# A change to a kernel

A Trainium2 kernel in raw Bass. Each change is traced through the code before it is run; then its result is given, and at the end why.

## The inputs

From the reference program:

~~~python
kernel_name = 'mk_macaron_d2_jaxref_r8_0ed636'
~~~

The reference program's inputs, by name, type and shape:

~~~text
L0_attn_x: float32 [1, 2048, 128]
L0_attn_A_log: float32 [128, 16]
L0_attn_W_B: float32 [16, 128]
L0_attn_W_C: float32 [128, 16]
L0_attn_D_skip: float32 [128]
L0_attn_log_dt: float32 [128]
L0_attn_W_in: float32 [256, 128]
L0_attn_b_in: float32 [256]
L0_attn_W_out: float32 [128, 128]
L0_attn_b_out: float32 [128]
L0_attn_ln_g: float32 [128]
L0_attn_ln_b: float32 [128]
L0_ffn_router_w: float32 [128, 8]
L0_ffn_router_b: float32 [8]
L0_ffn_expert_w: float32 [8, 128, 128]
L0_ffn_expert_b: float32 [8, 128]
L1_attn_Wq: float32 [128, 128]
L1_attn_Wk: float32 [128, 128]
L1_attn_Wv: float32 [128, 128]
L1_attn_Wo: float32 [128, 128]
L1_ffn_w1_w: float32 [512, 128]
L1_ffn_w1_s: float32 [512]
L1_ffn_w2_w: float32 [512, 128]
L1_ffn_w2_s: float32 [512]
L1_ffn_h1_w: float32 [512, 512]
L1_ffn_h1_s: float32 [512]
L1_ffn_h2_w: float32 [512, 512]
L1_ffn_h2_s: float32 [512]
L1_ffn_w3_w: float32 [128, 512]
L1_ffn_w3_s: float32 [128]
~~~

## The kernel

This version passes the check below. Parts that the changes do not touch are left out, as marked.

~~~python
import math
from contextlib import ExitStack
import numpy as np
import concourse.bass as bass
from concourse import mybir
F32 = mybir.dt.float32
F32R = mybir.dt.float32r
BF16 = mybir.dt.bfloat16
I32 = mybir.dt.int32
ALU = mybir.AluOpType
ACT = mybir.ActivationFunctionType
AX = mybir.AxisListType
P = 128
T = 2048
D = 128
NT = T // P
CH = 512
NC = T // CH
TPC = CH // P
E = 8
S = 16
HID = 512
HB = HID // P
NH = 16
DK = D // NH
G = 4
NG = NH // G
STEPS = NC * NG
EPS = 1e-5
NEG = -1e30
SCALE = 1.0 / math.sqrt(DK)
LAG = 6
PARTS = 3
PAIRS = [(a, b) for a in range(PARTS) for b in range(PARTS)]
KR = len(PAIRS) * DK
LEAD = 0.45
MR = 2
QS, PR = 4, 8
COL = {}
for _name, _n in (("ln_g", 1), ("ln_b", 1), ("b_x", 1), ("b_z", 1), ("D_skip", 1), ("log_dt", 1),
                  ("w1_s", HB), ("w2_s", HB), ("h1_s", HB), ("h2_s", HB), ("w3_s", 1), ("A_log", S)):
    COL[_name] = (sum(n for _, n in COL.values()), _n)
NCOL = sum(n for _, n in COL.values())
ROW = {}
for _name, _n in (("router_b", E), ("expert_b", E * D), ("b_out", D), ("log_dt", D), ("A_log", S * D)):
    ROW[_name] = (sum(n for _, n in ROW.values()), _n)
NROW = sum(n for _, n in ROW.values())
BIAS_N = ROW["log_dt"][0]
BIAS_ROWS = (0, 64, 96)
EBIAS = len(BIAS_ROWS)
EB_LO, EB_N = ROW["expert_b"][0], E * D + D
ANY = tuple(range(8))
SCORE, VALUE, MAXES, SIDE = (0, 1, 2), 3, (4, 5, 6), (6, 7)
FGS = 4
LOADS = PARTS
Q = 4
J2 = 2 * NT
FW = {"w1": (0, HID), "w2": (HID, HID), "h1": (2 * HID, HB * HID), "h2": (2 * HID + HB * HID, HB * HID),
      "w3": (2 * HID + 2 * HB * HID, HB * D)}
NFW = 2 * HID + 2 * HB * HID + HB * D
NFC = NFW // CH
# ... lines 62 to 74 stand in the diff
        self.fg_slot, self.fg_before, self.fg_user, self.n_fg = {}, {}, {}, 0
        self.rt_before, self.rt_user = {}, None
        self.glu_place, self.n_glu = {}, 0
        self.mlp_before, self.mlp_user = {}, {}
        self.queue_before, self.queue_last, self.tile_number, self.tiles = {}, {}, {}, []
    def add(self, stage, *args, banks=()):
        key = (stage, *args)
        self.asked.append(key)
        self.pools[key] = banks
        if stage == "expert":
            slot = (args[1] % 2, args[2] % 2)
            self.half_before[args] = self.half_slot.get(slot)
            self.half_slot[slot] = args
        if stage in ("glu", "hid", "down"):
            self.fg_slot[key] = self.n_fg % FGS
            self.fg_before[key] = self.fg_user.get(self.n_fg % FGS)
            self.fg_user[self.n_fg % FGS] = key
            self.n_fg += 1
        if stage == "glu":
            self.glu_place[key] = self.n_glu
            self.glu_place[self.n_glu] = key
            self.n_glu += 1
        if stage == "enter":
            self.mlp_before[args] = self.mlp_user.get(args[1] % 2)
            self.mlp_user[args[1] % 2] = args
        if stage == "proj2" and args[2] == 0:
            self.rt_before[args[:2]], self.rt_user = self.rt_user, args[:2]
        if stage in ("max", "score", "value", "proj2", "loadq"):
            self.queue_before[key] = self.queue_last.get(stage)
            self.queue_last[stage] = key
# ... lines 105 to 110 stand in the diff
        self.kinds[kind] = self.kinds.get(kind, 0) + 1
        self.nth[engine][key] = self.kinds[kind]
    def settle(self):
        jobs, waiting, follow = [], {}, {}
        for key in self.asked:
            for engine, ns, after, *more in stage_jobs(self, *key):
                jobs.append((engine, key, ns, after, more[0] if more else 0, more[1] if len(more) > 1 else ()))
        number = {(engine, key): i for i, (engine, key, *_) in enumerate(jobs)}
        opens = [0.0] * len(jobs)
        for i, (engine, key, _, after, *_) in enumerate(jobs):
            waiting[i] = 0
            for one in after:
                if one in number:
                    waiting[i] += 1
                    follow.setdefault(one, []).append(i)
                else:
                    opens[i] = max(opens[i], self.ended[one])
        can = {engine: [] for engine in ENGINES}
        events = [(opens[i], i) for i in range(len(jobs)) if not waiting[i]]
        events.sort()
        left, now = len(jobs), min(self.idle_at.values())
        while left:
            while events and events[0][0] <= now:
                i = events.pop(0)[1]
                can[jobs[i][0]].append(i)
            moved = False
            for engine in ENGINES:
                if self.idle_at[engine] > now:
                    continue
                for i in sorted(can[engine]):
                    _, key, ns, _, lag, gives = jobs[i]
                    banks = []
                    for pool in self.pools[key] if engine == PE else ():
                        free = [b for b in pool if b not in banks and self.free_at[b] <= now]
                        if free:
# ... lines 146 to 151 stand in the diff
                        self.free_at[b] = math.inf
                    can[engine].remove(i)
                    self.put(engine, key)
                    left -= 1
                    self.idle_at[engine] = now + ns
                    end = now + ns + lag + HOP
                    self.ended[engine, key] = end
                    for ref in gives:
                        self.free_at[self.bank[ref][0]] = end
                    for j in follow.get((engine, key), ()):
                        waiting[j] -= 1
                        opens[j] = max(opens[j], end - HOP if jobs[j][0] == engine and not lag else end)
                        if waiting[j] == 0:
                            events.append((opens[j], j))
                            events.sort()
                    moved = True
                    break
            if not moved:
                times = [t for t in [*self.idle_at.values(), *self.free_at] if now < t < math.inf] + [t for t, _ in events[:1]]
                assert times, [(e, [jobs[i][1] for i in sorted(can[e])][:4]) for e in ENGINES] + [jobs[k][:2] for k, n in waiting.items() if n][:20]
                now = min(times)
        self.asked = []
    def run(self, segment):
        for stage, args, banks in segment:
            self.add(stage, *args, banks=banks)
    def wave(self, entries):
        turn = 0
        while any(turn < start + len(segments) for start, segments in entries):
            for start, segments in entries:
                if 0 <= turn - start < len(segments):
                    self.run(segments[turn - start])
# ... lines 183 to 191 stand in the diff
        which, c = a
        if stage == "stats":
            before = {"moe1": [("in", f"x{c}")], "outer": [(GPS, ("sum", 0, c, t)) for t in range(TPC)],
                      "moe2": [(DVE, ("ssmout", c))], "mlp1": [(GPS, ("sum", 1, c, t)) for t in range(TPC)],
                      "att": [(DVE, ("out", 0, c))], "mlp2": [(DVE, ("wo", c))]}[which]
            return [(DVE, 950, before)]
        if stage == "aggr":
            outer = which == "outer"
            return [(DVE, 900 if outer else 700, [(DVE, ("stats", which, c))]), (GPS, 1200 if outer else 1100, [(DVE, key)])]
        if stage == "apply":
            return [(DVE, 1250, [(GPS, ("aggr", "outer" if which == "inner" else which, c))])]
        layer = ("mlp1", "mlp2").index(which) if which[:3] == "mlp" else None
        free = ()
        if layer is not None:
            user = plan.mlp_before.get((layer, c), plan.mlp_user.get(c % 2))
            free = [(PE, ("down", *user))] if user else []
        return [(PE, 550, [(DVE, ("apply", which, c)), ("in", "first"), *free])]
    if stage in ("logits", "bias", "top", "shift", "rank", "best", "pick", "gate"):
        n = a
        return {"logits": lambda: [(SCA, 630, [(PE, ("turn", ("moe1", "moe2")[a[0]], a[1]))], 0, [("turn", ("moe1", "moe2")[a[0]], a[1], 0)]),
                                   (PE, 1400, [(SCA, key)])],
                "bias": lambda: [(DVE, 320, [(PE, ("logits", *n))], 0, [("logits", *n, 0)])],
                "top": lambda: [(DVE, 200, [(DVE, ("bias", *n))])],
                "shift": lambda: [(DVE, 200, [(DVE, ("top", *n))]), (SCA, 300, [(DVE, key)])],
                "rank": lambda: [(DVE, 200, [(DVE, ("shift", *n))])],
                "best": lambda: [(DVE, 450, [(DVE, ("rank", *n)), (SCA, ("shift", *n))])],
                "pick": lambda: [(DVE, 350, [(DVE, ("best", *n))])],
                "gate": lambda: [(DVE, 250, [(DVE, ("pick", *n))])]}[stage]()
    if stage == "expert":
        layer, c, t = a
        before = plan.half_before[a]
        return [(PE, 2180, [(SCA, ("logits", layer, c)), ("in", "experts")] + [(SCA, ("ebias", r)) for r in range(EBIAS)]),
                (SCA, 1500, [(PE, key), (DVE, ("gate", layer, c))] + ([(GPS, ("sum", *before))] if before else [])),
                (DVE, 690, [(SCA, key)])]
    if stage == "mix":
        return [(DVE, 690, [(DVE, ("expert", *a))], 0, [("expert", *a, 0), ("expert", *a, 1)]), (GPS, 980, [(SCA, ("expert", *a))])]
    if stage == "sum":
        return [(GPS, 1000, [(DVE, ("mix", *a)), (GPS, ("mix", *a))])]
    if stage == "residual":
        return [(GPS, 3300, [(DVE, ("apply", "inner", *a))])]
    if stage in ("affine", "proj", "zgate", "bscale", "mixc", "skip", "gated", "ssmout"):
        c, = a
        return {"affine": lambda: [(SCA, 630, [(PE, ("turn", "inner", c))], 0, [("turn", "inner", c, 0)])],
                "proj": lambda: [(PE, 1750, [(SCA, ("affine", c)), ("in", "ssm")]), (SCA, 630, [(PE, key)], 0, [("proj", c, 0)])],
                "zgate": lambda: [(DVE, 700, [(PE, ("proj", c))], 0, [("proj", c, 1)]), (SCA, 630, [(DVE, key)]), (PE, 1300, [(SCA, ("proj", c))])],
                "bscale": lambda: [(DVE, 1100, [(PE, ("zgate", c)), (SCA, ("zgate", c)), (SCA, ("rate_clip",))], 0, [("zgate", c, 0)])],
                                "mixc": lambda: [(PE, 900, [(SPQ, ("regroup",))])],
                "skip": lambda: [(DVE, 760, [(PE, ("mixc", c))], 0, [("mixc", c, 0)])],
                "gated": lambda: [(DVE, 760, [(DVE, ("skip", c)), (DVE, ("bscale", c))]), (PE, 1600, [(DVE, key)] + [(SCA, ("ebias", r)) for r in range(EBIAS)])],
                "ssmout": lambda: [(DVE, 700, [(PE, ("gated", c)), (GPS, ("residual", c))], 0, [("gated", c, 0)])]}[stage]()
    powers = [(SCA, ("powers", n)) for n in range(S // 2)]
    if stage == "ebias":
        r, = a
        return [(SCA, 1200, [(DVE, ("ebias", r - 1))] if r else [("in", "rows")])] + ([(DVE, 1400, [(SCA, key)])] if r + 1 < EBIAS else [])
    if stage == "powers":
        return [(SCA, 500, [(DVE, ("rate_clip",))])]
    if stage == "krow":
        return [(PE, 950, powers), (SCA, 500, [(PE, key)], 0, [key + (0,)])]
    if stage == "reload":
        return [(SPQ, 450, [(GPS, ("lowpart", *a))], 2500)]
    if stage == "lowpart":
        n, = a
        return [(SPQ, 450, [("in", "mlp")] + ([(SPQ, ("reload", n - 2))] if n >= 2 else []), 3000), (SCA, 630, [(SPQ, key)]),
                (GPS, 1300, [(SCA, key)] + ([(DVE, ("lowpart", n - 2))] if n >= 2 else [])), (DVE, 700, [(GPS, key)])]
    simple = {"decay_exp": lambda: [(SCA, 2200, [("in", "params")]), (DVE, 200, [(SCA, key)])],
# ... lines 257 to 259 left out
              "rate_clip": lambda: [(DVE, 150, [(DVE, ("rate",))]), (PE, 400, [(DVE, ("step_clip",))]), (SCA, 200, [(PE, key)], 0, [key + (0,)])],
              "decays": lambda: [(SCA, 2000, [(DVE, ("rate",))])],
              "skew": lambda: [(SPQ, 3000, [(SCA, ("krow", q)) for q in range(S * P // CH)], 3000), (GPS, 800, powers)],
# ... lines 263 to 265 left out
              "scan": lambda: [(DVE, 750, [(SCA, ("state",)), (GPS, ("skew",))])],
# ... lines 267 to 275 left out
def lows(layer, c, k):
    if k == 0:
        return [(GPS, ("keep", layer, c, o)) for o in range(HB - 1)] + [(DVE, ("keepv", layer, c))]
    return [(DVE, ("hid", layer, c, k, o)) for o in range(HB)]
def fg_given(before):
# ... lines 281 to 286 left out
    return [(GPS, ("keep", *before[1:]))] if before[3] < HB - 1 else [(DVE, ("keepv", *before[1:3]))]
def late_jobs(plan, key, *a):
    stage = key[0]
    behind = [(PE, plan.queue_before[key])] if plan.queue_before.get(key) else []
    if stage == "enter":
        turned = ("turn", ("mlp1", "mlp2")[a[0]], a[1])
        return [(SCA, 640, [("phase", 0), (PE, turned)]), (DVE, 720, [(SCA, key)], 0, [turned + (0,)])]
# ... lines 294 to 305 left out
    if stage in ("keep", "keepv"):
        layer, c, ob = (*a, HB - 1)[:3]
        made = (SCA, 640, [(DVE, ("glu", layer, c, ob))] + ([("phase", 2)] if layer else []))
        return [made, (GPS, 1300, [(SCA, key)]) if stage == "keep" else (DVE, 720, [(SCA, key)])]
# ... lines 310 to 312 left out
    if stage == "xcopy":
        return [(SCA, 640, [(PE, ("turn", "att", *a))], 0, [("turn", "att", *a, 0)])]
    if stage == "rope":
        return [(SPQ, 900, [("phase", 0)] + ([(DVE, ("proj2", a[0], 1, 1))] if a[0] >= 0 else []), 4000)]
    if stage == "ones":
        return [(SPQ, 400, [("phase", 0 if a[0] < NC // 2 else 1)], 2000)]
    if stage == "proj2":
        c, what, k = a
        before = plan.rt_before[c, what]
        return [(PE, 880, [(SCA, ("xcopy", c)), *behind]),
                (DVE, 720, [(PE, key), (SPQ, ("rope", c - 2))] + ([(GPS, ("rsplit", *before))] if before else []), 0, [key + (0,)])]
    if stage == "rsum":
        c, what = a
        return [(GPS, 1300, [(DVE, ("proj2", *a, 0)), (DVE, ("proj2", *a, 1))]),
                (SCA, 640, [(GPS, key)] + ([(SPQ, ("rsplit", c - 1, what))] if c else []))]
    if stage == "rest":
        return [(GPS, 1300, [(SCA, ("rsum", *a))])]
    if stage == "rsplit":
        return [(SCA, 640, [(GPS, ("rest", *a))]), (GPS, 1300, [(SCA, key)]), (SPQ, 400, [(GPS, key)], 3000)]
    if stage == "loadk":
        c, = a
        landed = [(GPS, ("rows", NG * (c - 1)))] if c >= 2 else []
        return [(SPQ, LOADS * 450, [(SPQ, ("rsplit", c, 1)), ("phase", 0 if c < NC // 2 else 1), *landed], 10000)]
    if stage == "loadq":
        s, = a
        free = [(PE, ("value", s - QS, TPC * ((s - QS) // NG + 1) - 1))] if s >= QS else []
        return [(SPQ, LOADS * 450, [(SPQ, ("rsplit", s // NG, 0)), ("phase", 0 if s % QS < QS // 2 else 1)] + free, 3500)]
# ... lines 340 to 349 left out
    if stage == "rows":
        s, = a
        return [(PE, 450, [(DVE, ("tops", s))]), (DVE, 450, [(PE, key)] + ([(GPS, ("rows", s - 2))] if s >= 2 else []), 0, [key + (0,)]),
                (GPS, 1100, [(DVE, key)], 1800)]
    if stage == "score":
# ... lines 355 to 357 left out
        free = [(PE, ("value", *plan.tiles[tile - PR // G]))] if tile >= PR // G else [("phase", 1)]
        return [(PE, 4 + 0.42 * n + (59 if k >= TPC * c else 0), [(GPS, ("rows", s)), *behind] + [(SPQ, ("ones", q)) for q in range(c + 1)]),
                (SCA, 0.845 * n + 169, [(PE, key)] + free, 0, [key + (0,)])]
# ... lines 361 to 364 left out
        after = [(DVE, ("evict", s - 1))] if s and not k else []
        return [(PE, 55 + 1.86 * n, [(SCA, ("score", s, k, hh)) for hh in range(G)] + [(SCA, ("val", k // TPC)), *behind, *after])]
    if stage == "evict":
        s, = a
        return [(DVE, 690, [("phase", 1), (PE, ("value", s, TPC * (s // NG + 1) - 1))] + ([(PE, ("finish", s - 1))] if s else []))]
    if stage == "finish":
        s, = a
        c, g = divmod(s, NG)
        free = [(PE, ("ctx", c - 1))] if g == 0 and c else []
        return [(PE, 600, [(DVE, ("evict", s)), *free]), (DVE, 700, [(PE, key)], 0, [key + (0,)])]
    if stage == "ctx":
        c, = a
        free = [(PE, ("wo", c - 1))] if c else []
        return [(PE, 600, [(DVE, ("finish", NG * c + g)) for g in range(NG)] + free), (SCA, 640, [(PE, key)], 0, [key + (0,)])]
# ... lines 379 to 382 left out
def moe_steps(layer, c):
# ... lines 384 to 386 left out
    steps += [[("turn", (which, c), (ANY,))], one("logits", (ANY,)), [], one("bias"), one("top"), one("shift"),
              one("rank"), one("best"), one("pick")]
    for t in range(TPC):
        part = lambda stage, banks=(): [(stage, (layer, c, t), banks)]
        steps += [(one("gate") if t == 0 else []) + part("expert", (ANY, ANY)), part("mix"), part("sum")]
    return steps
def front_steps(c):
    one = lambda stage, banks=(): [(stage, (c,), banks)]
    steps = norm_steps("outer", c)[:2] + [[], [("apply", ("inner", c), ())], one("residual")]
    return steps + [[("turn", ("inner", c), (ANY,))], one("affine"), one("proj", (ANY, ANY)), one("zgate", (ANY,)), one("bscale")]
# ... lines 397 to 399 left out
def param_steps():
    one = lambda stage, args=(), banks=(): [(stage, args, banks)]
    steps = [one("decay_exp"), one("step_exp"), one("step_clip"), one("rate")]
    steps += [one("rate_clip", (), (ANY,)) + one("powers", (0,))] + [one("powers", (n,)) for n in range(1, S // 2)]
    steps += [one("decays")] + [one("krow", (q,), (ANY,)) for q in range(S * P // CH)]
# ... lines 405 to 413 left out
def mlp_steps(layer, c, pool, pool_in=ANY):
    part = lambda stage, *n, banks=(): [(stage, (layer, c, *n), banks)]
    which = ("mlp1", "mlp2")[layer]
    steps = norm_steps(which, c) + [[("turn", (which, c), (pool_in,))] + part("enter")]
    for ob in range(HB):
# ... lines 419 to 421 left out
        steps.append(seg + (part("keepv") if ob == HB - 1 else []))
# ... lines 423 to 426 left out
def prepare_steps(c, pool):
# ... lines 428 to 430 left out
    steps += [[("turn", ("att", c), (pool,))] + one("xcopy")]
# ... lines 432 to 447 left out
def make_plan():
# ... lines 449 to 453 left out
    plan.wave([(LAG * c, tail_steps(c) + moe_steps(1, c) + ([next(mlp[c]) for _ in range(MLP_IN - 1)] if c < 2 else [])) for c in range(NC)])
# ... lines 455 to 486 left out
    def go(steps, c, n, beside, per_step):
        for _ in range(n):
# ... lines 489 to 491 left out
            if c >= NC - 2:
                for _ in range(per_step):
                    next(beside, None)
    def mlps(steps, beside, per_step):
        for first in range(0, NC, 2):
# ... lines 497 to 499 left out
            ahead = [c for _ in range(MLP_IN) for c in (first + 2, first + 3)] if first + 2 < NC else []
            for c in cs:
                for _ in range(HB):
# ... lines 503 to 510 left out
        for _ in beside:
# ... lines 512 to 524 left out
    for s in range(STEPS):
# ... lines 526 to 529 left out
        if s == STEPS - 2:
            jobs = (next(mlp[q]) for _ in range(MLP_IN) for q in (0, 1))
# ... lines 532 to 558 left out
def build(nc, dram, out):
    plan = make_plan()
    nt, nv, na, ng, ns = (plan.nth[engine] for engine in (PE, DVE, SCA, GPS, SPQ))
    place = plan.bank
# ... lines 563 to 568 left out
    with ExitStack() as ctx:
        filled = [ctx.enter_context(nc.semaphore(f"filled{b}")) for b in range(8)]
        read = [ctx.enter_context(nc.semaphore(f"read{b}")) for b in range(8)]
        signals = ("x_in0 x_in1 x_in2 x_in3 ld_first ld_experts ld_rows ld_params ld_cols ld_idx ld_ssm ld_att ld_raw0 ld_raw1 fw_in0 fw_in1 k_out k_in y_rows regrouped "
                   "k_ones0 k_ones1 k_ones2 k_ones3 rope0 rope1 krows0 krows1 krows2 krows3 kparts0 kparts1 kparts2 kparts3 "
                   "qparts0 qparts1 qparts2 qparts3 qrows0 qrows1 qrows2 qrows3 mrows0 mrows1 mrows2 mrows3 y_out "
                   "constants cleared phase stat aggr var rstd xn topped shifted exped ranked best denom hot rdenom gates first_c last_c "
# ... lines 576 to 586 left out
        psum = ctx.enter_context(nc.psum_tensor("psum", [P, 8, CH], F32))
# ... lines 588 to 595 left out
        ident = sb("ident", [P, P])
# ... lines 597 to 641 left out
        krow = sb("krow", [1, S, 2 * P])
# ... lines 643 to 702 left out
        for key in plan.engines[SCA]:
# ... lines 704 to 709 left out
        def _(e):
            e.dma_start(X[:, tile_rows(0), :], xin[:, tile_rows(0), :]).then_inc(sem["x_in0"], 16)
            e.dma_start(ident[:], dram["ident"]).then_inc(sem["ld_first"], 16)
# ... lines 713 to 731 left out
            def skew():
                b, f = place["krow", S * P // CH - 1, 0]
                e.wait_ge(read[b], f + 1)
                e.dma_start(scratch.rearrange("s t -> (s t)").unsqueeze(0), krow[:].rearrange("p s t -> p (s t)")).then_inc(sem["k_out"], 16)
# ... lines 736 to 751 left out
            def rope_load(c):
                c += 2
                e.wait_ge(sem["phase"], 4)
# ... lines 755 to 759 left out
            def ones(c):
                e.wait_ge(sem["phase"], 4 if c < NC // 2 else 8)
# ... lines 762 to 767 left out
            def loadk(c):
                e.wait_ge(sem["phase"], 4 if c < NC // 2 else 8)
# ... lines 770 to 776 left out
            def loadq(s):
                c, g = divmod(s, NG)
                e.wait_ge(sem[f"qparts{c}"], 16 * PARTS)
                e.wait_ge(sem["phase"], 4 if s % QS < QS // 2 else 8)
# ... lines 781 to 790 left out
            does = {"skew": skew, "lowpart": raw_in, "regroup": regroup, "reload": reload, "rope": rope_load, "ones": ones, "rsplit": rsplit, "loadk": loadk, "loadq": loadq, "out": out_store}
            for stage, *args in plan.engines[SPQ]:
                does[stage](*args)
            e.wait_ge(sem["y_out"], 16 * NC)
        @block.gpsimd
        def _(e):
# ... lines 797 to 800 left out
            e.memset(krow[:], 0.0).then_inc(sem["constants"], 1)
# ... lines 802 to 806 left out
            def mix(layer, c, t):
                both = rest[:, c % 2, t % 2, 0, :]
                e.wait_ge(sem["last_c"], na["expert", layer, c, t])
# ... lines 810 to 812 left out
            def total(layer, c, t):
                other, (b0, f0), (b1, f1) = half[:, c % 2, t % 2, :], place["expert", layer, c, t, 0], place["expert", layer, c, t, 1]
# ... lines 815 to 842 left out
            def phase(n):
                e.drain().then_inc(sem["phase"], 1)
                if n == 0:
                    e.wait_ge(sem["phase"], 4)
# ... lines 847 to 869 left out
            does = {"aggr": aggr, "mix": mix, "sum": total, "residual": residual, "skew": skewed_carry, "lowpart": lowpart,
                    "phase": phase, "keep": keep, "rsum": rsum, "rest": rest_of, "rsplit": rsplit, "rows": rows_out}
            for stage, *args in plan.engines[GPS]:
                does[stage](*args)
        @block.scalar
        def _(e):
# ... lines 876 to 889 left out
            def logits(layer, c):
                b, f = place["turn", ("moe1", "moe2")[layer], c, 0]
# ... lines 892 to 896 left out
            def expert(layer, c, t):
                (b0, f0), (b1, f1) = place["expert", layer, c, t, 0], place["expert", layer, c, t, 1]
# ... lines 899 to 908 left out
            def affine(c):
                b, f = place["turn", "inner", c, 0]
# ... lines 911 to 913 left out
            def proj(c):
                b, f = place["proj", c, 0]
                e.wait_ge(filled[b], f + 1)
                e.activation(XP[:, tokens(c)], psum[:, b, :], ACT.Identity, bias=col("b_x")).then_inc(read[b], 1)
            def zgate(c):
                b, f = place["proj", c, 1]
# ... lines 920 to 929 left out
            def rate_clip():
                b, f = place["rate_clip", 0]
# ... lines 932 to 941 left out
            def krow_out(q):
                b, f = place["krow", q, 0]
                e.wait_ge(sem["constants"], 1)
                e.wait_ge(filled[b], f + 1)
                e.activation(krow[:, 4 * q:4 * q + 4, P - 1:2 * P - 1], psum[0:1, b, :].rearrange("p (s t) -> p s t", s=4), ACT.Copy).then_inc(read[b], 1)
# ... lines 947 to 967 left out
            def phase(n):
                e.drain().then_inc(sem["phase"], 1)
            def enter(layer, c):
                b, f = place["turn", ("mlp1", "mlp2")[layer], c, 0]
                e.wait_ge(sem["phase"], 4)
# ... lines 973 to 981 left out
            def keep(layer, c, ob):
                (b, f), gk = place["glu", layer, c, ob, 1], fg_slot["glu", layer, c, ob]
                if layer == 1:
                    e.wait_ge(sem["phase"], 12)
# ... lines 986 to 1016 left out
            def xcopy(c):
                b, f = place["turn", "att", c, 0]
# ... lines 1019 to 1035 left out
            def score(s, k, hh):
# ... lines 1037 to 1040 left out
                else:
                    e.wait_ge(sem["phase"], 8)
# ... lines 1043 to 1051 left out
            does = {"ebias": split, "logits": logits, "shift": shift, "expert": expert, "affine": affine, "proj": proj, "zgate": zgate,
                    "decay_exp": decay_exp, "step_exp": step_exp, "rate_clip": rate_clip, "powers": two_powers, "decays": decays,
                    "krow": krow_out, "conv_in": conv_in, "reverse": reverse, "state": state, "conv_out": conv_out, "lowpart": rounding, "phase": phase,
                    "enter": enter, "glu": glu, "keep": keep, "keepv": keepv, "hid": hid, "down": down, "xcopy": xcopy, "rsum": rsum,
                    "rsplit": rsplit, "val": val, "score": score, "ctx": ctx_out}
            for stage, *args in plan.engines[SCA]:
                does[stage](*args)
        @block.vector
        def _(e):
# ... lines 1061 to 1106 left out
            def bias(layer, c):
                b, f = place["logits", layer, c, 0]
# ... lines 1109 to 1112 left out
            def top_logit(layer, c):
                b, f = place["logits", layer, c, 0]
# ... lines 1115 to 1138 left out
            def weigh(to, layer, c, t, k):
                b, _ = place["expert", layer, c, t, k // 4]
                return e.scalar_tensor_tensor(to, psum[:, b, tcol(k % 4)], gates[:, c, t, k:k + 1], to, ALU.mult, ALU.add)
            def expert(layer, c, t):
                n = na["expert", layer, c, t]
# ... lines 1144 to 1148 left out
            def mix(layer, c, t):
                n, (b0, _), (b1, _) = nv["expert", layer, c, t], place["expert", layer, c, t, 0], place["expert", layer, c, t, 1]
# ... lines 1151 to 1154 left out
            def zgate(c):
                b, f = place["proj", c, 1]
                e.wait_ge(filled[b], f + 1)
                e.tensor_scalar(ZS[:, tokens(c)], psum[:, b, :], col("b_z"), None, ALU.add).then_inc(read[b], 1)
            def bscale(c):
                (b, f), (bd, fd) = place["zgate", c, 0], place["rate_clip", 0]
# ... lines 1161 to 1165 left out
                e.wait_ge(sem["tanh_z"], na["zgate", c])
# ... lines 1167 to 1184 left out
            def rate_clip():
# ... lines 1186 to 1223 left out
            def phase(n):
# ... lines 1225 to 1227 left out
                e.drain().then_inc(sem["phase"], 1)
                if n == 0:
                    e.wait_ge(sem["scales"], 1)
                    e.wait_ge(sem["phase"], 4)
            def enter(layer, c):
                b, f = place["turn", ("mlp1", "mlp2")[layer], c, 0]
# ... lines 1234 to 1302 left out
            def evict(s):
                e.wait_ge(sem["phase"], 8)
# ... lines 1305 to 1308 left out
                e.tensor_copy(cu[:], psum[:, VALUE, :]).then_inc(sem["evicted"], 1)
# ... lines 1310 to 1320 left out
            does = {"stats": norm_stats, "aggr": aggr, "apply": apply, "ebias": split, "bias": bias, "top": top_logit, "shift": shift,
                    "rank": rank, "best": best, "pick": pick, "gate": gate, "expert": expert, "mix": mix, "zgate": zgate,
                    "bscale": bscale, "decay_exp": decay_exp, "step_clip": step_clip, "rate": rate, "rate_clip": rate_clip, "scan": scan,
                    "skip": skip, "gated": gated, "ssmout": ssm_out, "lowpart": lowpart, "lowmax": lowmax_all, "lowflag": lowflag,
                    "scales": scales, "phase": phase, "enter": enter, "glu": glu, "keepv": keepv, "hid": hid, "out": mlp_out,
                    "proj2": proj2, "max": largest, "tops": tops, "rows": rows_out, "evict": evict, "finish": finish, "wo": wo_out}
            for stage, *args in plan.engines[DVE]:
                does[stage](*args)
        @block.tensor
        def _(e):
            e.wait_ge(sem["ld_first"], 32)
            def turn(which, c):
                b, f = place["turn", which, c, 0]
                e.wait_ge(read[b], f)
                e.wait_ge(sem["xn"], nv["apply", which, c])
                for t in range(TPC):
                    i = e.transpose(psum[:, b, tcol(t)], xn[:, c, t, :], ident[:])
                i.then_inc(filled[b], 1)
            def logits(layer, c):
                (bt, ft), (b, f) = place["turn", ("moe1", "moe2")[layer], c, 0], place["logits", layer, c, 0]
# ... lines 1341 to 1345 left out
            def expert(layer, c, t):
# ... lines 1347 to 1349 left out
                for h in range(2):
                    b, f = place["expert", layer, c, t, h]
# ... lines 1352 to 1354 left out
            def proj(c):
                bt, ft = place["turn", "inner", c, 0]
                e.wait_ge(sem["ld_ssm"], 80)
                e.wait_ge(read[bt], ft + 1)
                for n in range(2):
                    b, f = place["proj", c, n]
                    e.wait_ge(read[b], f)
                    e.matmul(psum[:, b, :], winT[:, D * n:D * (n + 1)], XT[:, c, :], start=True, stop=True).then_inc(filled[b], 1)
            def zgate(c):
                (bx, fx), (b, f) = place["proj", c, 0], place["zgate", c, 0]
# ... lines 1365 to 1370 left out
            def rate_clip():
                b, f = place["rate_clip", 0]
# ... lines 1373 to 1376 left out
            def krow_in(q):
                b, f = place["krow", q, 0]
                e.wait_ge(read[b], f)
                e.wait_ge(sem["powers"], S // 2)
                e.matmul(psum[0:1, b, :], meanw[:, 0:1], powers[:, 4 * q:4 * q + 4, 0:P], start=True, stop=True).then_inc(filled[b], 1)
            def token_rows_made():
                for c in range(NC):
                    bt, ft = place["zgate", c, 0]
                    e.wait_ge(read[bt], ft + 1)
            def conv_in():
                b, f = place["conv_in", 0]
                e.wait_ge(read[b], f)
                e.wait_ge(sem["decays"], 1)
                token_rows_made()
                for q in range(Q):
                    for g in range(S // Q):
                        i = e.matmul(psum[32 * g:32 * g + J2, b, tcol(q)], Bt[:, Q * g + q, :], decay[:, Q * g + q, :], start=True, stop=True, skip_group_check=True)
                i.then_inc(filled[b], 1)
            def reverse():
                b, f = place["reverse", 0]
                e.wait_ge(read[b], f)
                token_rows_made()
                e.matmul(psum[:, b, :], mirror[:], Bt[:].rearrange("p s j -> p (s j)"), start=True, stop=True).then_inc(filled[b], 1)
            def state():
                (b, f), (bi, fi) = place["state", 0], place["conv_in", 0]
                e.wait_ge(read[b], f)
                e.wait_ge(read[bi], fi + 1)
                for q in range(Q):
                    i = e.transpose(psum[:, b, tcol(q)], within[:, q, :], ident[:])
                i.then_inc(filled[b], 1)
            def toeplitz():
                (b, f), (br, fr) = place["toeplitz", 0], place["reverse", 0]
                e.wait_ge(read[b], f)
                e.wait_ge(sem["k_in"], 16)
                e.wait_ge(read[br], fr + 1)
                for q in range(Q):
                    for g in range(S // Q):
                        e.matmul(psum[32 * g:32 * g + J2, b, tcol(q)], BtR[:, Q * g + q, :], toep[:, Q * g + q, :], start=q == 0, stop=False, skip_group_check=True)
            def conv_out():
                b, f = place["toeplitz", 0]
                e.wait_ge(sem["scan"], 1)
                for q in range(Q):
                    for g in range(S // Q):
                        i = e.matmul(psum[32 * g:32 * g + NT, b, tcol(q)], H[:, Q * g + q, 0:NT], powers[:, Q * g + q, 1:P + 1], start=False, stop=q == Q - 1, skip_group_check=True)
                i.then_inc(filled[b], 1)
            def mixc(c):
                b, f = place["mixc", c, 0]
                e.wait_ge(read[b], f)
                e.wait_ge(sem["regrouped"], 16)
                e.matmul(psum[:, b, :], wcT[:], xmT[:, tokens(c)], start=True, stop=True).then_inc(filled[b], 1)
            def gated(c):
                b, f = place["gated", c, 0]
                e.wait_ge(read[b], f)
                e.wait_ge(sem["y2"], nv["gated", c])
                for t in range(TPC):
                    e.matmul(psum[:, b, tcol(t)], partsel[:], ebparts[:, E * D:E * D + D], start=True, stop=False)
                    i = e.matmul(psum[:, b, tcol(t)], YT[:, c, tcol(t)], woutT[:], start=False, stop=True)
                i.then_inc(filled[b], 1)
            def lowmax():
                b, f = place["lowmax", 0]
# ... lines 1437 to 1442 stand in the diff
                if n == 0:
                    b, f = place["lowmax", 0]
                    e.wait_ge(read[b], f + 1)
                    low["flag"] = e.alloc_register("low_part_flag")
                    e.reg_load(low["flag"], flag[0:1, 0:1])
                    low["none"] = e.alloc_register("no_low")
                    e.reg_mov(low["none"], 0)
                if n == 2:
                    e.wait_ge(sem["evicted"], STEPS)
            def product(b, pairs, dt):
                n = 2 * len(pairs)
                terms = [(act, w) for high, low_part, w in pairs for act, w in ((high, w), (low_part, w))]
                for i, (act, w) in enumerate(terms):
                    act, wt = (act, fw[:, w]) if dt is None else (act.bitcast(dt), fw[:, w].bitcast(dt))
                    m = e.matmul(psum[:, b, :], wt, act, start=i == 0, stop=i == n - 1)
                m.then_inc(filled[b], 1)
            def glu(layer, c, ob):
                (b1, f1), (b2, f2) = place["glu", layer, c, ob, 0], place["glu", layer, c, ob, 1]
                bt, ft = place["turn", ("mlp1", "mlp2")[layer], c, 0]
                e.wait_ge(sem["fw_in0"], 16 * ((NFC + 1) // 2))
                e.wait_ge(sem["fw_in1"], 16 * (NFC // 2))
                e.wait_ge(read[bt], ft + 1)
                e.wait_ge(read[b1], f1)
                e.wait_ge(read[b2], f2)
                one = [(inH[:, c % 2, :], inL[:, c % 2, :], W("w1", 0, ob))]
                two = [(inH[:, c % 2, :], inL[:, c % 2, :], W("w2", 0, ob))]
                with e.If_eq(low["flag"], low["none"]):
                    product(b1, one, None)
                    product(b2, two, None)
                with e.Else():
                    product(b1, one, F32)
                    product(b2, two, F32)
            def hid(layer, c, k, ob):
                (b, f), src = place["hid", layer, c, k, ob, 0], k - 1
                if k == 1:
                    e.wait_ge(sem["keep_low"], max(ng["keep", layer, c, o] for o in range(HB - 1)))
                    e.wait_ge(sem["keepv"], nv["keepv", layer, c])
                else:
                    e.wait_ge(sem["hid_low"], max(nv["hid", layer, c, 1, o] for o in range(HB)))
                e.wait_ge(read[b], f)
                jobs = [(hidH[:, src, c % 2, kb, :], hidL[:, src, c % 2, kb, :], W(f"h{k}", kb, ob)) for kb in range(HB)]
                with e.If_eq(low["flag"], low["none"]):
                    product(b, jobs, None)
                with e.Else():
                    product(b, jobs, F32)
            def down(layer, c):
                b, f = place["down", layer, c, 0]
                e.wait_ge(sem["hid_low"], max(nv["hid", layer, c, 2, o] for o in range(HB)))
                e.wait_ge(read[b], f)
                jobs = [(hidH[:, 0, c % 2, kb, :], hidL[:, 0, c % 2, kb, :], W("w3", kb, 0)) for kb in range(HB)]
                with e.If_eq(low["flag"], low["none"]):
                    product(b, jobs, None)
                with e.Else():
                    product(b, jobs, F32)
            def mlp_out(layer, c):
                (b, f), (bd, fd), gk = place["out", layer, c, 0], place["down", layer, c, 0], fg_slot["down", layer, c]
                e.wait_ge(read[b], f)
                e.wait_ge(read[bd], fd + 1)
                for t in range(TPC):
                    i = e.transpose(psum[:, b, tcol(t)], fg[:, gk, tcol(t)], ident[:])
                i.then_inc(filled[b], 1)
            def proj2(c, what, k):
                (b, f), (bt, ft) = place["proj2", c, what, k, 0], place["turn", "att", c, 0]
# ... lines 1506 to 1525 left out
                i.then_inc(filled[b], 1)
            def rows_in(s):
                b, f = place["rows", s, 0]
                e.wait_ge(read[b], f)
                e.wait_ge(sem["mneg"], nv["tops", s])
                for t in range(TPC):
                    i = e.transpose(psum[:, b, :].bitcast(BF16)[0:MR * G, tcol(t)], mneg[:, s % 2, t, :, :].rearrange("p m h -> p (m h)"), identb[:])
                i.then_inc(filled[b], 1)
            def score(s, k, hh):
                (b, f), (c, g) = place["score", s, k, hh, 0], divmod(s, NG)
                lo, h, diag = max(0, k - TPC * c) * P, G * g + hh, k >= TPC * c
                if (k, hh) == (0, 0):
                    e.wait_ge(sem[f"mrows{s % QS}"], 16 * MR * (s // QS + 1))
                    for n in range(c + 1):
                        e.wait_ge(sem[f"k_ones{n}"], 16)
                e.wait_ge(read[b], f)
                i = e.matmul(psum[:, b, lo:CH], ks[k // TPC][:, h, tcol(k % TPC)], qs[s % QS][:, hh, lo:CH], start=True, stop=not diag)
                if diag:
                    i = e.matmul(psum[:, b, lo:lo + P], identb[:], mask_kq[:], start=False, stop=True)
                i.then_inc(filled[b], 1)
            def value(s, k):
                b, (c, g) = VALUE, divmod(s, NG)
                lo, last = max(0, k - TPC * c) * P, k == TPC * (c + 1) - 1
                if k == 0 and s:
                    e.wait_ge(sem["evicted"], s)
                if k % TPC == 0:
                    bv, fv = place["val", k // TPC, 0]
                    e.wait_ge(read[bv], fv + 1)
                for hh in range(G):
                    bx, fx = place["score", s, k, hh, 0]
                    e.wait_ge(read[bx], fx + 1)
                    slot = prob_slot(s, k, hh)
                    i = e.matmul(psum[32 * hh:32 * hh + DK + 1, b, lo:CH], vaug[:, k, G * g + hh, :], prob[:, slot, lo:CH],
                                 start=k == 0, stop=last, skip_group_check=True)
                i.then_inc(sem["value"], 1)
            def finish(s):
                b, f = place["finish", s, 0]
                e.wait_ge(read[b], f)
                e.wait_ge(sem["evicted"], s + 1)
                for t in range(TPC):
                    i = e.transpose(psum[:, b, tcol(t)], cu[:, tcol(t)], ident[:])
                i.then_inc(filled[b], 1)
            def ctx_in(c):
                b, f = place["ctx", c, 0]
                e.wait_ge(read[b], f)
                for g in range(NG):
                    bf, ff = place["finish", NG * c + g, 0]
                    e.wait_ge(read[bf], ff + 1)
                for t in range(TPC):
                    i = e.transpose(psum[:, b, tcol(t)], cx[:, t, :], ident[:])
                i.then_inc(filled[b], 1)
            def wo_in(c):
                (b, f), (bx, fx) = place["wo", c, 0], place["ctx", c, 0]
                e.wait_ge(read[b], f)
                e.wait_ge(read[bx], fx + 1)
# ... lines 1581 to 1587 stand in the diff
            for stage, *args in plan.engines[PE]:
                does[stage](*args)
def kernel(**inputs):
    import ml_dtypes
    import concourse.bacc as bacc
    from concourse.bass_utils import run_bass_kernel_spmd as run
    a = {k: np.asarray(v) for k, v in inputs.items()}
    c = np.ascontiguousarray
    arrays = {}
    arrays["x"] = c(a["L0_attn_x"].reshape(T, D))
    arrays["ident"] = np.eye(P, dtype=np.float32)
    sel = np.zeros((P, P))
    sel[list(BIAS_ROWS)] = 1
    arrays["partsel"] = sel.astype(ml_dtypes.bfloat16)
    arrays["mirror"] = c(np.eye(P, dtype=np.float32)[::-1])
    arrays["identb"] = np.eye(P).astype(ml_dtypes.bfloat16)
    upper = np.triu(np.ones((P, P)), 1) * NEG
    arrays["mask_qk"] = upper.astype(ml_dtypes.bfloat16)
    arrays["mask_kq"] = c(upper.T).astype(ml_dtypes.bfloat16)
    arrays["revidx"] = np.tile(np.arange(E, 0, -1, dtype=np.float32), TPC)[None]
    arrays["steps"] = np.arange(0, P + 1, dtype=np.float32)[None]
    arrays["back"] = np.arange(P - 1, -1, -1, dtype=np.float32)[:, None]
    arrays["ones"] = np.ones((1, NH * CH), ml_dtypes.bfloat16)
    arrays["router_w"] = a["L0_ffn_router_w"]
    arrays["expert_wT"] = c(a["L0_ffn_expert_w"].transpose(1, 0, 2).reshape(D, E * D))
    vec = lambda v: v.reshape(-1, P).T
    arrays["cols"] = c(np.concatenate([
        vec(a["L0_attn_ln_g"]), vec(a["L0_attn_ln_b"]), vec(a["L0_attn_b_in"]), vec(a["L0_attn_D_skip"]), vec(a["L0_attn_log_dt"]),
        vec(a["L1_ffn_w1_s"]), vec(a["L1_ffn_w2_s"]), vec(a["L1_ffn_h1_s"]), vec(a["L1_ffn_h2_s"]), vec(a["L1_ffn_w3_s"]),
        a["L0_attn_A_log"]], axis=1))
    arrays["rows"] = c(np.concatenate([
        a["L0_ffn_router_b"], a["L0_ffn_expert_b"].reshape(-1), a["L0_attn_b_out"], a["L0_attn_log_dt"],
        a["L0_attn_A_log"].T.reshape(-1)])[None])
    arrays["W_inT"] = c(a["L0_attn_W_in"].T)
    arrays["W_outT"] = c(a["L0_attn_W_out"].T)
    arrays["W_BT"] = c(a["L0_attn_W_B"].T)
    arrays["W_CT"] = c(a["L0_attn_W_C"].T)
    swap = np.arange(D) ^ 1
    wq, wk = a["L1_attn_Wq"], a["L1_attn_Wk"]
    arrays["wide"] = c(np.stack([wq.T, wq[swap].T, wk.T, wk[swap].T, a["L1_attn_Wv"].T]))
    arrays["WoT"] = c(a["L1_attn_Wo"].T)
    blocks = lambda w: w.T.reshape(-1, P, w.shape[0]).transpose(1, 0, 2).reshape(P, -1)
    arrays["mlp_w"] = c(np.concatenate([blocks(a[f"L1_ffn_{n}_w"]) for n in ("w1", "w2", "h1", "h2", "w3")], axis=1))
    freq = (np.float32(1.0) / np.float32(10000.0) ** (np.arange(0, DK, 2, dtype=np.float32) / np.float32(DK))).astype(np.float32)
    angle = (np.arange(T, dtype=np.float32)[None, :] * freq[:, None]).astype(np.float32)
    cos, sin = np.cos(angle).astype(np.float32), np.sin(angle).astype(np.float32)
    cos8, sin8 = np.repeat(cos, 2, axis=0), np.stack([-sin, sin], axis=1).reshape(DK, T)
    arrays["rope"] = c(np.stack([np.tile(cos8, (NH, 1)), np.tile(sin8, (NH, 1))]))
    nc = bacc.Bacc("TRN2", target_bir_lowering=False, num_devices=1)
    dram, fed = {}, {}
    for name, v in arrays.items():
        fed[f"in_{name}"] = v
        dram[name] = nc.dram_tensor(f"in_{name}", v.shape, mybir.dt.from_np(v.dtype), kind="ExternalInput").ap()
    out = nc.dram_tensor("out", (1, T, D), F32, kind="ExternalOutput").ap()
    build(nc, dram, out)
    r = run(nc, [fed], core_ids=[0])
    return r.results[0]["out"]
~~~

## The check

Each version is built for the chip and then run in the instruction-level simulator with its race detector on. The run must end, and the outputs must be finite and agree with the reference within bounds. A version can fail by a data race, a semaphore race, a deadlock, NaN or inf, wrong values, a read of memory that it has not written, or a refusal by the build. The simulator fills memory that was never written with NaN and refuses most reads of bytes that still belong to an earlier tile. The race detector takes semaphore waits and drains, with what follows from them, as order. Queue order serves between TensorE's matmuls and transposes, except in the row-tile case below; on another engine it does not order a compute instruction's write after an earlier compute instruction's read, whatever the distance. It also counts as data races, when nothing orders them, two engines on one PSUM bank and 32-partition quadrant, reads included; two matmuls from different row tiles of one tiling mode into one bank and quadrant; and two Pool instructions in which different Q7 cores both read or both write the same 16 partitions, the cores being counted from each operand's start partition. A wait on an engine's compute instruction covers its earlier compute instructions. Most reads of SBUF or PSUM bytes last written under another tensor's name are refused, padding included.

## Change 1, to the kernel above

~~~diff
--- before.py
+++ after.py
@@ -62,13 +62,14 @@
 PE, DVE, SCA, GPS, SPQ = "tensor", "vector", "scalar", "gpsimd", "sync"
 ENGINES = (PE, DVE, SCA, GPS, SPQ)
 HOP = 90
+FILL, FILL_GAP = 110, 800
 LANDING = {"x0": 5, "x1": 12, "x2": 16, "x3": 17, "first": 6, "experts": 12, "rows": 11, "params": 18, "cols": 11, "ssm": 20, "mlp": 25}
 class Plan:
     def __init__(self):
         self.asked, self.bank, self.pools = [], {}, {}
         self.engines = {engine: [] for engine in ENGINES}
         self.nth = {engine: {} for engine in ENGINES}
-        self.kinds = {}
+        self.kinds, self.filler = {}, []
         self.fills, self.free_at = [0] * 8, [0.0] * 8
         self.idle_at, self.ended = {engine: 0.0 for engine in ENGINES}, {("in", name): 1000.0 * us for name, us in LANDING.items()}
         self.half_before, self.half_slot = {}, {}
@@ -105,6 +106,16 @@
         if stage == "score" and args[:2] not in self.tile_number:
             self.tile_number[args[:2]] = len(self.tiles)
             self.tiles.append(args[:2])
+    def fill(self, until):
+        gap = until - self.idle_at[PE]
+        count = int((gap - 150) * (1.0 if gap < 2000 else 0.8) / FILL)
+        free = [b for b in range(8) if self.free_at[b] <= self.idle_at[PE]]
+        if gap >= FILL_GAP and self.idle_at[PE] and free:
+            key = ("keep_clock", len(self.filler), count)
+            b = min(free, key=lambda b: self.free_at[b])
+            self.bank[key + (0,)] = (b, self.fills[b])
+            self.filler.append(key)
+            self.put(PE, key)
     def put(self, engine, key):
         self.engines[engine].append(key)
         kind = (engine, key[0])
@@ -146,6 +157,8 @@
                             banks.append(min(free, key=lambda b: self.free_at[b]))
                     if engine == PE and len(banks) < len(self.pools[key]):
                         continue
+                    if engine == PE:
+                        self.fill(now)
                     for n, b in enumerate(banks):
                         self.bank[key + (n,)] = (b, self.fills[b])
                         self.fills[b] += 1
@@ -183,9 +196,12 @@
             turn += 1
     def barrier(self, n):
         self.settle()
+        over = max(self.idle_at[engine] for engine in (PE, DVE, SCA, GPS)) + HOP
+        self.fill(over)
+        self.idle_at[PE] = max(self.idle_at[PE], over - HOP)
         for engine in (PE, DVE, SCA, GPS):
             self.put(engine, ("phase", n))
-        self.ended["phase", n] = max(self.idle_at[engine] for engine in (PE, DVE, SCA, GPS)) + HOP
+        self.ended["phase", n] = over
 def stage_jobs(plan, stage, *a):
     key = (stage, *a)
     if stage in ("stats", "aggr", "apply", "turn"):
@@ -1437,6 +1453,11 @@
                 e.wait_ge(read[b], f)
                 e.wait_ge(sem["lowall"], 1)
                 e.matmul(psum[0:1, b, 0:1], lowall[:], lowall[:], start=True, stop=True).then_inc(filled[b], 1)
+            def keep_clock(n, count):
+                b, f = place["keep_clock", n, count, 0]
+                e.wait_ge(read[b], f)
+                for _ in range(count):
+                    e.matmul(psum[:, b, 0:P], ident[:], ident[:], start=True, stop=True)
             low = {}
             def phase(n):
                 e.drain().then_inc(sem["phase"], 1)
@@ -1581,7 +1602,7 @@
                 for t in range(TPC):
                     i = e.matmul(psum[:, b, tcol(t)], cxT[:, tcol(t)], wo[:], start=True, stop=True)
                 i.then_inc(filled[b], 1)
-            does = {"turn": turn, "logits": logits, "expert": expert, "proj": proj, "zgate": zgate, "rate_clip": rate_clip, "krow": krow_in,
+            does = {"turn": turn, "keep_clock": keep_clock, "logits": logits, "expert": expert, "proj": proj, "zgate": zgate, "rate_clip": rate_clip, "krow": krow_in,
                     "conv_in": conv_in, "reverse": reverse, "state": state, "toeplitz": toeplitz, "conv_out": conv_out, "mixc": mixc, "gated": gated, "lowmax": lowmax, "phase": phase,
                     "glu": glu, "hid": hid, "down": down, "out": mlp_out, "proj2": proj2, "val": val, "max": largest, "rows": rows_in,
                     "score": score, "value": value, "finish": finish, "ctx": ctx_in, "wo": wo_in}
~~~

### Trace

1. The hunks in order.
 - Constants: `FILL, FILL_GAP = 110, 800`. Plan gains the list `filler`.
 - New `Plan.fill(until)`: computes the PE gap, picks a bank from `range(8)`, and records a place without raising `fills`. It puts a `keep_clock` job on PE.
 - `settle`: `self.fill(now)` runs before each PE job is placed.
 - `barrier`: fills up to `over`, raises PE's idle time, and reuses `over` for `ended`.
 - New PE function `keep_clock`: waits on `read[b]`, then issues `count` matmuls of ident by ident into `psum[:, b, 0:P]`. It increments nothing.
 - `does` gains the name.

2. Operands. `ident` is an F32 SBUF tile [128,128]. Its load increments `ld_first`, and PE starts with `e.wait_ge(sem["ld_first"], 32)` before any stage, so the bytes are present under that name. The output is 128 fp32 columns, 512 bytes, inside one 2 KiB bank. `count` is at least int((800-150)/110) = 5, so the loop is never empty. The operands are legal.

3. The key has three parts. `key = ("keep_clock", len(self.filler), count)`, so `does[stage](*args)` passes n and count, and `place["keep_clock", n, count, 0]` matches `key + (0,)`. The first n is 0, and each append raises it. The names agree.

4. Does `put` on a filler disturb the semaphore counts? `put` counts per `(engine, key[0])`. "keep_clock" is its own kind, so `nt` values of other PE stages stay put. `filled[b]` is not incremented, and `fills[b]` is not either. The next job on b keeps place (b, f) and its reader still waits `filled[b] >= f+1`, raised only by the real producer. The semaphore arithmetic holds.

5. An ordinary bank, for example one holding a `turn`. Suppose it has had f = 2 fills, both given back. The filler waits `read[b] >= 2`, so both readers have finished. Then 5 or more matmuls write columns 0 to 127. The next `turn` has f = 2, is later on PE, and overwrites. PSUM writes by matmuls land in issue order, and the new reader waits on the later transposes' increment. No reader sees the filler's data. If the job about to be placed has chosen the same bank, the filler is put first with the same f, which is the same case.

6. An open accumulation in an allocated bank: `toeplitz` leaves `stop=False` and `conv_out` continues in the same bank. The allocator sets `self.free_at[b] = math.inf` for banks taken from the pool, until a job gives the ref back. Such a bank fails `self.free_at[b] <= self.idle_at[PE]`. Likewise `expert` banks stay held until `mix` gives them. These close on that line.

7. Are there banks used without the pool? `value` does: `b, (c, g) = VALUE, divmod(s, NG)` with VALUE = 3, with no `place` lookup, no wait on `read[3]` and no increment of `filled[3]`. It finishes with `i.then_inc(sem["value"], 1)`. The reader is `e.tool` no: it is `e.tensor_copy(cu[:], psum[:, VALUE, :]).then_inc(sem["evicted"], 1)`. Its scheduling entry is `return [(DVE, 690, [("phase", 1), (PE, ("value", ...` and lists no given ref, while finish lists `[key + (0,)]`. Bank 3 is thus guarded by PE order, the semaphores `value` and `evicted`, and the phases. The printed code shows nothing that marks `free_at[3]` busy. Lines 449 to 558 are only partly printed, so a marking there is not visible.

8. Which bank does `fill` choose during attention? `b = min(free, key=lambda b: self.free_at[b])`. Banks 0 to 2 cycle through scores, 4 to 6 through maxes, 6 and 7 through side work, each with a recent release. Bank 3 was last released before phase 1, and its `free_at` stays at that old time. It is then always free and normally the minimum. The chooser therefore tends to prefer exactly the accumulator bank.

9. Does the filler wait on anything that protects bank 3? `e.wait_ge(read[b], f)` with b = 3 and f = the old fill count: all those reads finished before phase 1, so it passes at once. `evicted` is not waited on.

10. Is there a gap of 800 ns with bank 3 live? Take the last step, s = 15. `value(15, 15)` ends on PE at time t. `ended` is t + 90. `evict(15)` takes 690 on DVE and ends at t + 780, plus HOP = t + 870. `finish(15)` on PE opens at t + 870. With no other PE work the gap is 870, at least 800, so count = int((870-150)/110) = 6. At s = 15 the scores and maxes have run out. The side jobs printed for `STEPS - 2` are the MLP entry steps, mostly norms and a turn, so little may fill it. If a barrier settles there, `fill(over)` sees at least the same span. Whether other PE work sits there depends on left-out lines.

11. Consequence there: after the last value matmul, PE goes on to six writes of bank 3, all four quadrants, while DVE waits on value's semaphore and then copies bank 3. No wait orders filler against `evict`. `phase(2)` and `finish` wait `evicted`, but they stand after the filler. That is two engines on one bank with nothing between them.

12. A middle trip, for example a pause inside step s = 0, while `value` waits for probabilities. A filler between `value(0,0)` and `value(0,1)` has `start=True`. It overwrites columns 0 to 127 and clears the bank's has_written bits in all quadrants (the Trainium skill, PSUM page), so the next `start=False` matmul replaces the partial sums. That would give wrong numbers, but it needs a gap inside a group.

13. `barrier`: `self.idle_at[PE] = max(..., over - HOP)` changes only the plan's times. Order changes stay consistent because waits derive from the plan. Each filler wait concerns reads already scheduled before it, so no cycle appears.

14. Weighing. Ordinary banks close by `read[b]` and PE order. Bank 3 sits outside that protocol, and `fill` takes `range(8)` without leaving out VALUE. The forecast is a data race between filler matmuls and the DVE eviction, with damaged sums as a second fault. What could still save it is an unseen reservation of bank 3 or an attention phase without 800 ns gaps.

Verdict before the run: it fails with a data race (chance of passing: 21 in 100).

### Result

The version produced NaN or inf.

~~~text
NonfiniteError: rl_135 has 4064 nonfinite elements, 24.8046875%
~~~

## Trying a fix

Steps 8, 11 and 12 found it: a filler on bank 3. 4064 of 16384 is 127 tokens × G × DK, likely in one `cx[:, t, :]`: `ident` in columns 0 to 127 leaves each head's sum at partition `32 * hh + DK` zero except one. `fill` must exclude `VALUE`.

~~~diff
--- before.py
+++ after.py
@@ -110,5 +110,5 @@
         gap = until - self.idle_at[PE]
         count = int((gap - 150) * (1.0 if gap < 2000 else 0.8) / FILL)
-        free = [b for b in range(8) if self.free_at[b] <= self.idle_at[PE]]
+        free = [b for b in range(8) if b != VALUE and self.free_at[b] <= self.idle_at[PE]]
         if gap >= FILL_GAP and self.idle_at[PE] and free:
             key = ("keep_clock", len(self.filler), count)
~~~

With `VALUE` left out, no filler can touch the accumulator, in the middle of a step or before `evict`. Every other bank named in the printed code is placed by the allocator and guarded by `read[b]`. An empty list only skips a filler. What remains is a left-out PE stage that uses a bank without a place, or an order that the barrier's new PE time exposes; both look unlikely. Chance of passing: 88 in 100.

The patched version passed the check.

The run confirms that keeping fillers off `VALUE` removes the bad values; it does not show where the filler fell, and the patched version was not run on a chip. The patch cures the fault. It gives up fillers on bank 3 outside attention too, where the allocator does manage that bank. That the divisor lies at partition `32 * hh + DK` is a guess at left-out lines.

## Why change 1 failed

`fill` took bank 3 for free while it held live sums, because `value` and `evict` use that bank without the allocator. An allocator's word that a bank is free for a dummy write can be trusted only where it sees every use of the bank, or where waits or PE order keep the write out of the live span of the uses that it does not see. Before the change, PE order, `evicted` and the phases guarded bank 3. After `k = TPC * c`, `lo` is at least 128, so no later tile repairs columns 0 to 127.

A chip would be harmed (not run): by the Trainium skill's PSUM page, `first_mm` clears the bank's bits in written quadrants and overwrites its outputs.

The trace in hindsight. Steps 7 to 9 found the right bank. Step 12 stopped short: it said that the next `start=False` matmul replaces the partial sums. That is false for columns 0 to 127, because the filler sets their bits again, so such a matmul adds onto the identity; only sums in columns 128 to 511 are replaced. With c = 0 and k = 1, `lo` is 128, so in its own example `value(0,1)` does not reach columns 0 to 127 at all. Asking what an identity row does to a divisor would have pointed to inf or NaN.

Step 14 ranked the race with `evict` first, though step 10 had left open whether that gap was empty. That race is possible in the failing version, but the message does not show it. The patched version bars fillers from bank 3 altogether, so it has neither fault. Step 7 also contains a stray fragment, "`e.tool` no:", which names nothing in the code.

To carry over. When dummy matmuls are put into idle PE time, list every PSUM bank used by a fixed number outside the allocator. For an accumulator among them, work out which columns later matmuls still write and what the leftover values do to a divisor.
